# A change to a kernel

A Trainium2 kernel in raw Bass. Each change is traced through the code before it is run; then its result is given, and at the end why.

## The inputs

From the reference program:

~~~python
kernel_name = 'mk_macaron_d1_jaxref_r8_966d9e'
~~~

The reference program's inputs, by name, type and shape:

~~~text
L0_attn_hidden_states: float32 [16, 256, 128]
L0_attn_Wq: float32 [128, 128]
L0_attn_Wk: float32 [128, 128]
L0_attn_Wv: float32 [128, 128]
L0_attn_Wb: float32 [128, 4]
L0_attn_conv_q_w: float32 [128, 4]
L0_attn_conv_k_w: float32 [128, 4]
L0_attn_conv_v_w: float32 [128, 4]
L0_attn_ms_w3: float32 [128, 3]
L0_attn_ms_w15: float32 [128, 15]
L0_attn_ms_w31: float32 [128, 31]
L0_attn_kernel_mix_w: float32 [96, 32]
L0_attn_channel_mixer_w: float32 [128, 128]
L0_attn_fusion_w1: float32 [140, 256]
L0_attn_fusion_b1: float32 [256]
L0_attn_fusion_w2: float32 [256, 12]
L0_attn_fusion_b2: float32 [12]
L0_attn_o_norm_w: float32 [32]
L0_attn_Wo: float32 [128, 128]
L0_ffn_gate_w: float32 [8, 128]
L0_ffn_wi_gate: float32 [8, 512, 128]
L0_ffn_wi_up: float32 [8, 512, 128]
L0_ffn_wo: float32 [8, 128, 512]
~~~

## The kernel

This version passes the check below. Parts that the changes do not touch are left out, as marked.

~~~python
from contextlib import ExitStack
import numpy as np
import concourse.bass as bass
from concourse import mybir
F32 = mybir.dt.float32
F32R = mybir.dt.float32r
BF16 = mybir.dt.bfloat16
U32 = mybir.dt.uint32
ALU = mybir.AluOpType
ACT = mybir.ActivationFunctionType
AX = mybir.AxisListType
P = 128
BATCH, SEQ, D = 16, 256, 128
H, DH = 4, 32
CHUNK = 32
NT = BATCH * SEQ // P
TPP = 4
NPAIR = NT // TPP
PT = TPP * P
NCH = SEQ // CHUNK
QC = P // CHUNK
E, TOPK, F = 8, 2, 512
CAP = int(BATCH * SEQ / E * 1.25)
SLOTS = E * CAP
CT = CAP // P
HALF = CAP // 2
# ... lines 27 to 32 stand in the diff
YB = NT + 2 * TPP
NGRP = NT // GRP
NOUT = 3 * H
LN_EPS, L2_EPS, RMS_EPS = 1e-5, 1e-6, 1e-5
C_ID, C_HEAD, C_UP, C_ONE = 0, 128, 256, 384
C_NEG, C_INC, C_IOTA, C_EYE = 512, 544, 576, 584
C_END = C_EYE + CHUNK * CHUNK
def shape_constants():
    c = np.zeros((P, C_END), np.float32)
    p = np.arange(P)
    c[:, C_ID:C_ID + P] = np.eye(P)
    c[:, C_HEAD:C_HEAD + P] = p[:, None] // DH == p[None, :] // DH
    c[:, C_UP:C_UP + P] = p[:, None] < p[None, :]
    c[:, C_ONE:C_ONE + P] = 1.0
    e = np.arange(CHUNK)
    c[:, C_NEG:C_NEG + CHUNK] = -1.0 * (e[None, :] < p[:, None] % CHUNK)
    c[:, C_INC:C_INC + CHUNK] = p[:, None] % CHUNK <= e[None, :]
# ... lines 50 to 53 left out
    return ap.to_broadcast(list(shape))
class Memory:
    def __init__(self, nc, ctx):
        self.nc, self.ctx = nc, ctx
    def sb(self, name, shape, dt=F32):
        return self.ctx.enter_context(self.nc.sbuf_tensor(name, list(shape), dt))
    def ps(self, name, shape, dt=F32):
        return self.ctx.enter_context(self.nc.psum_tensor(name, list(shape), dt))
    def sem(self, name):
        return self.ctx.enter_context(self.nc.semaphore(name))
def prepare(nc, io, keep):
    with ExitStack() as ctx:
        m = Memory(nc, ctx)
        k = keep
        wqkv = m.sb("wqkv", [P, 3, D])
        taps = m.sb("taps", [P, TAPS, 3 * D])
        ms3, ms15, ms31 = m.sb("ms3", [P, 3]), m.sb("ms15", [P, 15]), m.sb("ms31", [P, 31])
# ... lines 71 to 76 stand in the diff
        pbase = m.ps("pbase", [P, 512])
        loaded, mixed, cleared = m.sem("loaded"), m.sem("mixed"), m.sem("cleared")
        based, wiped, folded = m.sem("based"), m.sem("wiped"), m.sem("folded")
        block = ctx.enter_context(nc.Block())
        loads = [
# ... lines 82 to 88 stand in the diff
        ] + [(onorm[DH * h:DH * h + DH, :], io.onorm.rearrange("(d a) -> d a", a=1)) for h in range(H)]
        @block.sync
        def _(sp):
            for dst, src in loads:
                sp.dma_start(dst, src).then_inc(loaded, 16)
            sp.wait_ge(wiped, 1)
            for h in range(H):
                sp.dma_start(mixT[DH * h:DH * h + DH, 3 * DH * h:3 * DH * h + 3 * DH], io.mixT).then_inc(mixed, 16)
            sp.wait_ge(wiped, 2)
            for c in range(TOPK):
                queue = io.queue[c].rearrange("(p r) d -> p (r d)", p=P)
                for n in range(SLOTS // P // 20):
                    sp.dma_start(queue[:, n * 20 * D:(n + 1) * 20 * D], zero[:]).then_inc(cleared, 16)
                sp.dma_start(io.rows[c][SLOTS:SLOTS + 1, :], zero[0:1, 0:D]).then_inc(cleared, 16)
            sp.wait_ge(cleared, 16 * TOPK * (SLOTS // P // 20 + 1))
        @block.tensor
        def _(pe):
            pe.wait_ge(loaded, 16 * len(loads))
            pe.wait_ge(mixed, 16 * H)
            for s in range(3):
                mm = pe.matmul(pbase[:, s * D:s * D + D], mixT[:, s * D:s * D + D], chan[:], start=True, stop=True)
            mm.then_inc(based, 1)
        @block.vector
        def _(dve):
            dve.memset(mixT[:], 0.0).then_inc(wiped, 1)
            dve.memset(zero[:], 0.0).then_inc(wiped, 1)
            dve.memset(k.eps[:, 0:1], LN_EPS)
            dve.memset(k.eps[:, 1:2], L2_EPS)
            dve.memset(k.eps[:, 2:3], RMS_EPS)
            dve.memset(k.slot[:], 0)
            dve.wait_ge(loaded, 16 * len(loads))
# ... lines 120 to 142 stand in the diff
    def done(self, ins):
        self.n += 1
        ins.then_inc(self.sem, 1)
        self.eng.wait_ge(self.sem, self.base + self.n)
def wait_apart(eng, sem, value, beat):
    eng.wait_ge(sem, value)
    eng.sem_inc(beat, 1)
def layernorm_stats(dve, link, stat, mv, tiles, varied, beat):
    for j, tile in enumerate(tiles):
        last = dve.bn_stats(stat[:, j, :], tile)
    link(last)
    dve.sem_inc(beat, 1)
    for j in range(len(tiles)):
        last = dve.bn_aggr(mv[:, j, :], stat[:, j, :])
    last.then_inc(varied, 1)
def scatter(pool, k, io, j, c, sent):
    pool.indirect_dma_start(io.queue[c], bass.IndirectOffsetOnAxis(ap=k.slot[:, j, c:c + 1], axis=0),
                            k.xn[:, j, :], None, bounds_check=SLOTS - 1, oob_is_err=False).then_inc(sent, 16)
def gather(pool, io, c, slot, dst, got):
    pool.indirect_dma_start(dst, None, io.rows[c], bass.IndirectOffsetOnAxis(ap=slot, axis=0)).then_inc(got, 16)
def route(nc, io, keep, name):
    k = keep
    with ExitStack() as ctx:
        m = Memory(nc, ctx)
        sem = lambda s: m.sem(f"{name}_{s}")
        sb = lambda s, shape, dt=F32: m.sb(f"{name}_{s}", shape, dt)
# ... lines 169 to 171 left out
        xnT = sb("xnT", [P, GRP * P])
# ... lines 173 to 176 left out
        before = sb("before", [P, GRP, TOPK * E], BF16)
# ... lines 178 to 182 left out
        chain, beat = sem("chain"), sem("beat")
        varied, rooted, normed, turned = sem("varied"), sem("rooted"), sem("normed"), sem("turned")
        evac, scored, gapped, powered = sem("evac"), sem("scored"), sem("gapped"), sem("powered")
# ... lines 186 to 194 left out
        def _(dve):
# ... lines 196 to 198 left out
            for g in range(NGRP):
                layernorm_stats(dve, link, stat, mv, [k.x[:, g * GRP + j, :] for j in range(GRP)], varied, beat)
                dve.wait_ge(rooted, g + 1)
                link(dve.reciprocal(rstd[:], std[:]))
                for j in range(GRP):
                    last = dve.tensor_scalar(xn[:, g * GRP + j, :], k.x[:, g * GRP + j, :],
                                             mv[:, j, 0:1], rstd[:, j:j + 1], ALU.subtract, ALU.mult)
# ... lines 206 to 211 left out
                dve.tensor_tensor(gap[:], top[:, :, 1], top[:, :, 0], ALU.subtract).then_inc(gapped, 1)
# ... lines 213 to 226 left out
                link(dve.tensor_tensor(prod[:], ppos[:, 0:GRP * TOPK * E].rearrange("p (a b) -> p a b", b=E),
                                       hot[:].rearrange("p a b c -> p (a b) c"), ALU.mult))
                link(dve.tensor_reduce(pos[:].rearrange("p a b -> p (a b)"), prod[:], AX.X, ALU.add))
                dve.tensor_scalar(valid[:], pos[:], float(CAP), None, ALU.is_lt)
                link(dve.scalar_tensor_tensor(place[:], idx[:], float(CAP), pos[:], ALU.mult, ALU.add))
                link(dve.scalar_tensor_tensor(place[:], place[:], -float(SLOTS), valid[:], ALU.add, ALU.mult))
# ... lines 233 to 237 left out
                link(dve.tensor_tensor(share[:, :, 1], share[:, :, 0], ratio[:], ALU.mult))
                link(dve.scalar_tensor_tensor(k.share[:, g * GRP:(g + 1) * GRP, :], share[:], 0.5, valid[:],
                                              ALU.mult, ALU.mult))
        @block.scalar
        def _(act):
            for g in range(NGRP):
                act.wait_ge(varied, g + 1)
                act.activation(std[:], mv[:, :, 1], ACT.Sqrt, bias=k.eps[:, 0:1]).then_inc(rooted, 1)
                for n in range(2):
                    act.wait_ge(turned, g * 2 + n + 1)
                    act.activation(xnT[:, n * 512:n * 512 + 512], ptr[:, n, :], ACT.Copy).then_inc(evac, 1)
# ... lines 249 to 251 left out
        def _(pe):
            for g in range(NGRP):
                pe.wait_ge(normed, g + 1)
                for n in range(2):
                    for j in range(4):
                        mm = pe.transpose(ptr[:, n, j * P:j * P + P], xn[:, g * GRP + n * 4 + j, :],
                                          k.const[:, C_ID:C_ID + P])
                    mm.then_inc(turned, 1)
                pe.wait_ge(evac, 2 * g + 2)
                for j in range(GRP):
                    mm = pe.matmul(plog[:, j * E:j * E + E], xnT[:, j * P:j * P + P], k.gate[:], start=True, stop=True)
                mm.then_inc(scored, 1)
# ... lines 264 to 277 left out
def experts(nc, io, keep, name):
    k = keep
    with ExitStack() as ctx:
        m = Memory(nc, ctx)
        sem = lambda s: m.sem(f"{name}_{s}")
        sb = lambda s, shape, dt=F32: m.sb(f"{name}_{s}", shape, dt)
        w = k.w
        xs = [sb(f"xs{i}", [P, CT, D]) for i in range(2)]
        xhi, xlo = ([sb(f"x{n}{i}", [P, CAP], F32R) for i in range(2)] for n in ("hi", "lo"))
        whi, wlo = ([sb(f"w{n}{i}", [P, 2, F], F32R) for i in range(2)] for n in ("hi", "lo"))
        sg = [sb(f"sg{i}", [P, HALF]) for i in range(2)]
        hid = [sb(f"hid{i}", [P, FT, CAP]) for i in range(2)]
        rows = [sb(f"rows{i}", [P, CT, D]) for i in range(2)]
# ... lines 291 to 295 left out
        beat = sem("beat")
        wfree, hfree = sem("wfree"), sem("hfree")
        turned, evac, gued, silued = sem("turned"), sem("evac"), sem("gued"), sem("silued")
# ... lines 299 to 307 left out
        def _(sp):
            for par in range(2):
                sp.sem_inc(wgot[par], 16)
            def load(c, e, par, weights=True):
                q = c * E + e
                wait_apart(sp, turned, q + 1, beat)
                sp.dma_start(xs[par][:], io.queue[c][bass.ds(e * CAP, CAP), :].rearrange(
                    "(s p) d -> p s d", p=P)).then_inc(xgot[par], 16)
                if weights:
                    wait_apart(sp, wfree, q - 1, beat)
                    load_expert(sp, io, w[par], e, wgot[par])
            def store(c, e, par):
                q = c * E + e
                wait_apart(sp, rready, 2 * q + 4, beat)
                sp.dma_start(io.rows[c][bass.ds(e * CAP, CAP), :].rearrange("(s p) d -> p s d", p=P),
                             rows[par][:]).then_inc(stored[c][par], 16)
# ... lines 324 to 339 left out
        def _(pe):
            pe.sem_inc(turned, 2)
            def turn(q, par, half):
                pe.wait_ge(xgot[par], 16 * half)
                for s in range(CT):
                    mm = pe.transpose(pt[:, s // 4, (s % 4) * P:(s % 4) * P + P], xs[par][:, s, :],
                                      k.const[:, C_ID:C_ID + P])
                mm.then_inc(turned, 1)
            def down(par, s):
                for f in range(FT):
                    mm = pe.matmul(po[:, s // 4, (s % 4) * P:(s % 4) * P + P], hid[par][:, f, s * P:s * P + P],
                                   w[par][:, 2, f * P:f * P + P], start=(f == 0), stop=(f == FT - 1))
                return mm
            def queue(q, par, half, follow):
                pe.wait_ge(evac, 2 * q + 2)
                pe.wait_ge(split, 4 * q + 4)
                for c in range(2):
                    for f in range(FT):
                        n = c * FT + f
                        pe.wait_ge(hfree, q * NB + n + 1)
                        cols = slice(c * HALF, c * HALF + HALF)
                        fs = slice(f * P, f * P + P)
                        for i, bank in enumerate((pg, pu)):
                            out = bank[n % 2][:, 0:HALF]
                            pe.matmul(out, whi[par][:, i, fs], xlo[par][:, cols], start=True, stop=False)
                            pe.matmul(out, wlo[par][:, i, fs], xhi[par][:, cols], start=False, stop=False)
                            pe.matmul(out, whi[par][:, i, fs], xhi[par][:, cols], start=False,
# ... lines 367 to 374 left out
                for s in range(HALF // P, CT):
                    mm = down(par, s)
                mm.then_inc(downed, 1)
# ... lines 378 to 384 left out
        def _(act):
            def evacuate(q, par):
                act.wait_ge(turned, q + 3)
                act.activation(xhi[par][:, 0:512], pt[:, 0, :], ACT.Copy).then_inc(evac, 1)
                act.activation(xhi[par][:, 512:CAP], pt[:, 1, 0:CAP - 512], ACT.Copy).then_inc(evac, 1)
            def high(par, half, i):
                act.wait_ge(wgot[par], 16 * half)
                act.activation(whi[par][:, i, :], w[par][:, i, :], ACT.Copy).then_inc(rounded, 1)
# ... lines 393 to 409 left out
        def _(dve):
            dve.sem_inc(hfree, 2)
            dve.sem_inc(rready, 2)
            def low_weights(q, par, i):
                dve.wait_ge(rounded, 2 * q + i + 1)
                dve.tensor_tensor(wlo[par][:, i, :], w[par][:, i, :], whi[par][:, i, :], ALU.subtract).then_inc(split, 1)
            def low_rows(q, par):
                dve.wait_ge(evac, 2 * q + 1)
                dve.tensor_tensor(xlo[par][:, 0:512], pt[:, 0, :], xhi[par][:, 0:512], ALU.subtract).then_inc(split, 1)
                dve.wait_ge(evac, 2 * q + 2)
                dve.tensor_tensor(xlo[par][:, 512:CAP], pt[:, 1, 0:CAP - 512], xhi[par][:, 512:CAP],
                                  ALU.subtract).then_inc(split, 1)
            def queue(q, par, follow=True):
                for n in range(NB):
# ... lines 424 to 426 left out
                    dve.tensor_tensor(hid[par][:, f, c * HALF:c * HALF + HALF], sg[n % 2][:],
                                      pu[n % 2][:, 0:HALF], ALU.mult).then_inc(hfree, 1)
# ... lines 429 to 434 left out
            def evacuate(q, par):
                flat = rows[par][:].rearrange("p a b -> p (a b)")
# ... lines 437 to 467 left out
def substitute(eng, link, nmat, inv, prod, first, last):
    for j in range(first, last):
        shape = [P, j + 1, CHUNK - 1 - j]
        part = prod[:, 0:shape[1] * shape[2]].rearrange("p (c i) -> p c i", c=shape[1])
        factor = nmat[:, j + 1:CHUNK, j:j + 1].rearrange("p i j -> p j i")
        link(eng.tensor_tensor(part, bc(inv[:, 0:j + 1, j:j + 1], shape), bc(factor, shape), ALU.mult))
        rest = inv[:, 0:j + 1, j + 1:CHUNK]
        link(eng.tensor_tensor(rest, rest, part, ALU.add))
def project(nc, io, keep):
    k = keep
    G = TPP * H
    with ExitStack() as ctx:
        m = Memory(nc, ctx)
        sem, sb = m.sem, m.sb
        slots = [sb(f"slots{i}", [P, TPP], U32) for i in range(2)]
        got = [sb(f"got{i}", [P, TPP, D]) for i in range(2)]
# ... lines 484 to 490 stand in the diff
        rn = sb("rn", [P, 2 * G])
        qk = sb("qk", [P, TPP, 2 * D])
        kq = sb("kq", [P, 2, PT])
        vpad = [sb(f"vpad{i}", [P, 2, LAGS - 1 + SEQ]) for i in range(2)]
        kb, vb = sb("kb", [P, PT]), sb("vb", [P, PT])
        low, loc = sb("low", [P, G, CHUNK]), sb("loc", [P, G, CHUNK])
        nmat = sb("nmat", [P, CHUNK, CHUNK])
        inv = sb("inv", [P, CHUNK, CHUNK])
        prod = sb("prod", [P, CHUNK * CHUNK])
        px, pk, pv = (m.ps(f"pp{i}", [P, 512]) for i in range(3))
        pq = px
        pm = m.ps("pm", [P, 512])
        pa = m.ps("pa", [P, 4, 512])
# ... lines 504 to 509 stand in the diff
        grammed, masked, weighted, saved = sem("grammed"), sem("masked"), sem("weighted"), sem("saved")
        padded, room, unmasked, factors = sem("padded"), sem("room"), sem("unmasked"), sem("factors")
        convolved, kept = sem("convolved"), sem("kept")
        ngot, inverted, istored, nsaved = sem("ngot"), sem("inverted"), sem("istored"), sem("nsaved")
        block = ctx.enter_context(nc.Block())
        NSAVE = 8
        NG = NPAIR // 2
        SPLIT = 15
        MS_AT = (0, 24, 29, 34, 50, MS)
        @block.gpsimd
        def _(pool):
            def collect_second(t, par):
                wait_apart(pool, indexed, t + 1, beat)
                for j in range(TPP):
                    gather(pool, io, 1, slots[par][:, j:j + 1], got[par][:, j, :], gathered[par])
            def weigh(t):
                pool.wait_ge(masked, t + 1)
                pool.tensor_tensor(low[:], low[:], bc(beta[:].unsqueeze(2), [P, G, CHUNK]),
                                   ALU.mult).then_inc(weighted, 1)
# ... lines 529 to 537 left out
        def _(dve):
# ... lines 539 to 550 left out
            def normalise(link, r, par):
                t = r * 2 + par
                dve.wait_ge(gathered[par], (r + 1) * 16 * TPP)
                tile = lambda j: k.x[:, bass.ds(t * TPP + j, 1), :].rearrange("p a d -> p (a d)")
                index(t + 2, par)
                for c in range(TOPK):
                    for j in range(TPP):
                        row = k.first[:, bass.ds(t * TPP + j, 1), :].rearrange("p a d -> p (a d)") if c == 0 \
                            else got[par][:, j, :]
                        last = dve.scalar_tensor_tensor(tile(j), row, k.share[:, bass.ds(t * TPP + j, 1), c], tile(j),
                                                        ALU.mult, ALU.add)
                    link(last)
                dve.sem_inc(indexed, 1)
                layernorm_stats(dve, link, stat, mv, [tile(j) for j in range(TPP)], varied, beat)
                dve.wait_ge(rooted, t + 1)
                link(dve.reciprocal(rstd[:], std[:]))
                for j in range(TPP):
                    last = dve.tensor_scalar(xn[:, j * D:j * D + D], tile(j), mv[:, j, 0:1], rstd[:, j:j + 1],
                                             ALU.subtract, ALU.mult)
# ... lines 570 to 575 stand in the diff
                dve.tensor_reduce(ss[:], sq[:].rearrange("p a (b c) -> p (a b) c", c=DH), AX.X,
                                  ALU.add).then_inc(summed, 1)
                dve.wait_ge(room, t + 1)
                link(dve.tensor_scalar(beta[:], tanhb[:], 0.5, 0.5, ALU.mult, ALU.add))
                dve.wait_ge(lengths, t + 1)
                link(dve.reciprocal(rn[:], rn[:]))
                for half in (1, 0):
                    part = slice(half * D, half * D + D)
                    dve.tensor_tensor(qk[:, :, part].rearrange("p a (b c) -> p a b c", c=DH),
                                      qkv[:, :, part].rearrange("p a (b c) -> p a b c", c=DH),
                                      bc(rn[:].rearrange("p (a b) -> p a b", a=TPP)[:, :, half * H:half * H + H]
                                         .unsqueeze(3), [P, TPP, H, DH]), ALU.mult).then_inc(scaled, 1)
                dve.wait_ge(turned3, 3 * t + 1)
                dve.tensor_copy(vpad[par][:, :, LAGS - 1:], pv[:].rearrange("p (b c) -> p b c", b=2)).then_inc(moved, 1)
                dve.wait_ge(turned3, 3 * t + 2)
                dve.tensor_copy(kq[:, 0, :], pk[:]).then_inc(moved, 1)
                dve.wait_ge(scaled, 2 * t + 2)
                b3 = bc(beta[:].rearrange("p (a b) -> p a b", a=TPP).unsqueeze(3), [P, TPP, H, DH])
                heads = lambda ap: ap.rearrange("p a (b c) -> p a b c", c=DH)
                dve.tensor_tensor(kb[:].rearrange("p (a b c) -> p a b c", a=TPP, c=DH),
                                  heads(qk[:, :, D:2 * D]), b3, ALU.mult).then_inc(factors, 1)
                dve.tensor_tensor(vb[:].rearrange("p (a b c) -> p a b c", a=TPP, c=DH),
                                  heads(qkv[:, :, 2 * D:3 * D]), b3, ALU.mult).then_inc(factors, 1)
                if ahead:
                    normalise(link, r + par, 1 - par)
                dve.wait_ge(grammed, t + 1)
                gram = lambda i: pa[:, :, 0:TPP * 2 * CHUNK].rearrange(
                    "p h (a g c) -> p h a g c", a=TPP, g=2)[:, :, :, i, :]
                mask = lambda c: bc(k.const[:, c:c + CHUNK].unsqueeze(1).unsqueeze(1), [P, H, TPP, CHUNK])
                to = lambda ap: ap.rearrange("p (a h) c -> p h a c", h=H)
                dve.tensor_tensor(to(low[:]), gram(0), mask(C_NEG), ALU.mult).then_inc(masked, 1)
                link(dve.tensor_tensor(to(loc[:]), gram(1), mask(C_INC), ALU.mult))
                dve.sem_inc(factors, 1)
# ... lines 609 to 615 stand in the diff
            normalise(steps.done, 0, 0)
            for par in range(2):
                pair(steps.done, 0, par, False)
            FIRST, LINKS = 18, 77
            assert steps.n == FIRST, steps.n
            with dve.Fori(1, NG - 1) as r:
                steps = Steps(dve, chain, FIRST + (r - 1) * LINKS)
                for par in range(2):
                    pair(steps.done, r, par, True)
                assert steps.n == LINKS, steps.n
            steps = Steps(dve, chain, FIRST + (NG - 2) * LINKS)
            for par in range(2):
                pair(steps.done, NG - 1, par, True, ahead=(par == 0))
        @block.scalar
        def _(act):
            def keep_ms(t):
                act.wait_ge(convolved, t + 1)
                act.activation(k.ms[:, bass.ds(t * TPP, TPP // 2), :].rearrange("p a b -> p (a b)"), pm[:, 0:SEQ],
                               ACT.Copy).then_inc(kept, 1)
            def root(t):
                act.wait_ge(varied, t + 1)
                act.activation(std[:], mv[:, :, 1], ACT.Sqrt, bias=k.eps[:, 0:1]).then_inc(rooted, 1)
# ... lines 638 to 644 stand in the diff
                    act.activation(tanhb[:, j * H:j * H + H], pa[:, j, 3 * D:3 * D + H], ACT.Tanh,
                                   scale=0.5).then_inc(silued, 1)
                act.wait_ge(silued, (t + 1) * TPP)
                act.activation(sq[:], qkv[:, :, 0:2 * D], ACT.Square).then_inc(squared, 1)
                act.wait_ge(summed, t + 1)
# ... lines 650 to 656 stand in the diff
            root(1)
            with act.Fori(1, NPAIR - 1) as t:
                pair(t)
                root(t + 1)
                keep_ms(t - 1)
            pair(NPAIR - 1)
            for t in (NPAIR - 2, NPAIR - 1):
                keep_ms(t)
        @block.tensor
        def _(pe):
            ident = k.const[:, C_ID:C_ID + P]
            def convolve(t, par, part):
                if part == 0:
                    pe.wait_ge(kept, t + 1)
                for i in range(MS_AT[part], MS_AT[part + 1]):
                    j, lag = i // LAGS, i % LAGS
                    at = LAGS - 1 - lag + j * P
                    mm = pe.matmul(pm[:, j * P:j * P + P], vpad[par][:, 0, at:at + P], k.lag[:, lag, :],
                                   start=(lag == 0), stop=(lag == LAGS - 1))
                if part == len(MS_AT) - 2:
                    mm.then_inc(convolved, 1)
            def pair(t, par, before):
                fill = (lambda part: convolve(t - 1, 1 - par, part)) if before else (lambda part: None)
                fill(0)
                pe.wait_ge(normed, t + 1)
                for j in range(TPP):
# ... lines 683 to 697 stand in the diff
                    mm = pe.transpose(pv[:, j * P:j * P + P], qkv[:, j, 2 * D:3 * D], ident)
                mm.then_inc(turned3, 1)
                fill(3)
                for half, bank in ((1, pk), (0, pq)):
                    pe.wait_ge(scaled, 2 * t + 2 - half)
                    for j in range(TPP):
                        mm = pe.transpose(bank[:, j * P:j * P + P], qk[:, j, half * D:half * D + D], ident)
                    mm.then_inc(turned3, 1)
                fill(4)
                wait_apart(pe, moved, 3 * (t + 1), beat)
                for j in range(TPP):
                    for n in range(QC):
                        at = j * P + n * CHUNK
                        for h in range(H):
                            rows = slice(h * DH, h * DH + DH)
                            mm = pe.matmul(pa[n * CHUNK:n * CHUNK + CHUNK, h, j * 64:j * 64 + 64],
                                           kq[rows, 0, at:at + CHUNK], kq[rows, :, at:at + CHUNK],
                                           start=True, stop=True)
                mm.then_inc(grammed, 1)
            pe.sem_inc(unmasked, 1)
            pair(0, 0, False)
            pair(1, 1, True)
            with pe.Fori(1, NG) as r:
                pair(r * 2, 0, True)
                pair(r * 2 + 1, 1, True)
            for part in range(len(MS_AT) - 1):
                convolve(NPAIR - 1, 1, part)
        @block.sync
        def _(sp):
            def save(t, field, src):
                dst = io.pair[bass.ds(t * P, P), field * PT:field * PT + PT]
                if len(src.shape) == 3:
# ... lines 730 to 737 stand in the diff
                save(t, 1, qk[:, :, D:2 * D])
                wait_apart(sp, moved, 3 * (t + 1), beat)
                save(t, 0, kq[:, 1, :])
                sp.dma_start(io.pair[bass.ds(t * P, P), 7 * PT:7 * PT + SEQ],
                             vpad[par][:, 1, LAGS - 1:]).then_inc(saved, 16)
                wait_apart(sp, factors, 3 * (t + 1), beat)
                save(t, 3, kb[:])
                save(t, 4, vb[:])
                save(t, 5, loc[:].rearrange("p a b -> p (a b)"))
                wait_apart(sp, weighted, t + 1, beat)
                for n in range(QC):
                    dst = io.low[bass.ds((t * QC + n) * G, G), :].rearrange("g (c e) -> c g e", e=CHUNK)
                    sp.dma_start(dst, low[n * CHUNK:n * CHUNK + CHUNK, :, :]).then_inc(nsaved, 16)
                wait_apart(sp, nsaved, (t + 1) * 16 * QC, beat)
                wait_apart(sp, saved, (t + 1) * 16 * NSAVE, beat)
                sp.sem_inc(room, 1)
            def reload(r):
                sp.dma_start(nmat[:].rearrange("p a b -> p (a b)"), io.low[bass.ds(r * P, P), :]).then_inc(ngot, 16)
            def store(r):
                wait_apart(sp, inverted, r + 1, beat)
# ... lines 758 to 771 left out
def attend(nc, io, keep):
    k = keep
    G = TPP * H
    with ExitStack() as ctx:
        m = Memory(nc, ctx)
        sem, sb = m.sem, m.sb
# ... lines 778 to 781 left out
        v, xnT = sb("a_v", [P, TPP, D]), sb("a_xnT", [P, PT])
        vpad = sb("a_vpad", [P, LAGS - 1 + SEQ])
# ... lines 784 to 790 left out
        mix, part = sb("mix", [P, TPP, D]), sb("part", [P, TPP, D])
# ... lines 792 to 798 left out
        chain, rowchain, beat = sem("achain"), sem("rowchain"), sem("abeat")
# ... lines 800 to 802 left out
        padded, convolved = sem("apadded"), sem("aconvolved")
# ... lines 804 to 815 left out
        FILL = Fill(solve=(14, 3, 3), scan=3, start=3, logits=2, read=2, update=2)
        @block.sync
        def _(sp):
# ... lines 819 to 826 left out
            def load_scan(t):
# ... lines 828 to 830 left out
                sp.dma_start(vpad[:, LAGS - 1:], io.pair[bass.ds(t * P, P), 7 * PT:7 * PT + SEQ]).then_inc(scangot, 16)
            def load_gate(t):
                wait_apart(sp, mixed, t + 1, beat)
                load(t, v[:].rearrange("p a b -> p (a b)"), 2, gategot)
                load(t, xnT[:], 6, gategot)
# ... lines 836 to 839 left out
            for first, last in ((1, 2 * LAST), (2 * LAST, NPAIR)):
                with sp.Fori(first, last) as t:
                    wait_apart(sp, solved, t, beat)
                    load_solve(t)
                    load_gate(t - 1)
                    wait_apart(sp, out, t, beat)
# ... lines 846 to 857 left out
        def _(pe):
            ident = k.const[:, C_ID:C_ID + P]
            def solve(j):
                for n in range(QC):
                    rows = slice(n * CHUNK, n * CHUNK + CHUNK)
                    for h in range(H):
                        g, at = j * H + h, j * D + h * DH
                        pe.matmul(po[rows, at:at + DH], inv[rows, g, :], vb[rows, at:at + DH], start=True, stop=True)
                        mm = pe.matmul(pw[h * DH:h * DH + DH, n, j * CHUNK:j * CHUNK + CHUNK],
                                       kb[rows, at:at + DH], inv[rows, g, :], start=True, stop=True)
                return mm
            def outputs(n, b):
                j, rows = 2 * b + n // QC, slice(n % QC * CHUNK, n % QC * CHUNK + CHUNK)
                if n:
                    at = j * P + n % QC * CHUNK
                    pe.matmul(po[rows, j * D:j * D + D], qT[:, at:at + CHUNK], state[b][n % 3][:],
                              start=True, stop=False, skip_group_check=True)
                for h in range(H):
                    col = j * D + h * DH
                    mm = pe.matmul(po[rows, col:col + DH], loc[rows, j * H + h, :],
                                   u[rows, j, h * DH:h * DH + DH], start=(n == 0), stop=True,
                                   skip_group_check=True)
                return mm
            def convolve(first, count):
                for i in range(first, min(first + count, MS)):
                    j, lag = i // LAGS, i % LAGS
                    at = LAGS - 1 - lag + j * P
                    mm = pe.matmul(pm[:, j * P:j * P + P], vpad[:, at:at + P], k.lag[:, lag, :],
                                   start=(lag == 0), stop=(lag == LAGS - 1))
                    if i == MS - 1:
                        mm.then_inc(convolved, 1)
                return min(first + count, MS)
            def step(t, n, at):
                j0, rows = n // QC, slice(n % QC * CHUNK, n % QC * CHUNK + CHUNK)
                for b in range(2):
                    j = 2 * b + j0
                    col = j * P + n % QC * CHUNK
                    if n:
                        pe.wait_ge(stated[b], t * (NCH - 1) + n)
                        pe.matmul(pread[b][rows, 0:D], wT[:, col:col + CHUNK], state[b][n % 3][:],
                                  start=True, stop=True).then_inc(reads[b], 1)
                if n:
                    outputs(n - 1, 0)
                    at = convolve(at, FILL.read)
                for b in range(2):
                    j = 2 * b + j0
                    if n:
                        wait_apart(pe, subbed[b], t * (NCH - 1) + n, beat)
                    if n < NCH - 1:
                        pe.matmul(pstate[b][:, 0:D], kn[rows, j * D:j * D + D], u[rows, j, :],
# ... lines 908 to 910 left out
                at = convolve(at, FILL.start if n == 0 else FILL.update if n < NCH - 1 else MS)
# ... lines 912 to 914 left out
                return at
            def turn_means(q):
                pe.wait_ge(meaned, q + 1)
                for j in range(TPP):
                    mm = pe.transpose(pf[0:NOUT, j * P:j * P + P], mean[:, j, :], ident)
                mm.then_inc(meanturned, 1)
            def hide(q):
                pe.wait_ge(meankept, q + 1)
                pe.wait_ge(gategot, (q + 1) * 16 * GATELOADS)
                for f, bank in enumerate((pf, pg)):
                    if f:
                        pe.wait_ge(added, q + 1)
                    pe.matmul(bank[:], k.w1[:, f * P:f * P + P], xnT[:], start=True, stop=False)
                    pe.matmul(bank[:], k.w1s[:, f * P:f * P + P], meanT[:], start=False,
                              stop=True).then_inc(hidden, 1)
            def logits(q, at):
                pe.wait_ge(gelued, 2 * (q + 1))
                for j in range(TPP):
                    at = convolve(at, FILL.logits)
                    for f in range(2):
                        mm = pe.matmul(pf[:, j * NOUT:j * NOUT + NOUT], hdn[:, f, j * P:j * P + P], k.w2[:, f, :],
                                       start=(f == 0), stop=(f == 1))
                mm.then_inc(gated, 1)
                return at
            def turn_mixture(q):
                pe.wait_ge(scaled, q + 1)
                for j in range(TPP):
                    mm = pe.transpose(pg[:, j * P:j * P + P], mix[:, j, :], ident)
                mm.then_inc(oturned, 1)
            def output(q):
                pe.wait_ge(okept, q + 1)
                for j in range(TPP):
                    mm = pe.matmul(pg[:, j * P:j * P + P], oT[:, j * P:j * P + P], k.wout[:], start=True, stop=True)
                mm.then_inc(done, 1)
            def stage(t, gate, finish):
                pe.wait_ge(solvegot, (t + 1) * 16 * SOLVELOADS)
                wait_apart(pe, outed, 2 * t + 1, beat)
# ... lines 952 to 957 left out
                wait_apart(pe, outed, 2 * t + 2, beat)
                solve(1)
                at = convolve(0, FILL.solve[0])
                solve(2)
                at = convolve(at, FILL.solve[1])
                solve(3).then_inc(solved, 1)
                at = convolve(at, FILL.solve[2])
                if gate:
                    hide(t - 1)
                at = convolve(at, FILL.scan)
                pe.wait_ge(taken, 2 * (t + 1))
                at = step(t, 1, step(t, 0, at))
                if gate:
                    at = logits(t - 1, at)
                for n in range(2, NCH):
                    at = step(t, n, at)
                assert at == MS
# ... lines 975 to 978 left out
            pe.wait_ge(padded, 1)
# ... lines 980 to 990 left out
        def _(dve):
# ... lines 992 to 994 left out
            def means(q):
                dve.wait_ge(outed, 2 * q + 4)
                dve.wait_ge(gategot, (q + 1) * 16 * GATELOADS)
                for i, src in enumerate((ms(q), delta[:], v[:])):
                    last = dve.tensor_reduce(mean[:, :, i * H:i * H + H],
# ... lines 1000 to 1006 left out
            def lower(q, link):
# ... lines 1008 to 1012 left out
                dve.tensor_tensor(lg[:], lg[:], bc(top[:].unsqueeze(2), [P, G, 3]), ALU.subtract).then_inc(lowered, 1)
            def weights(q, link):
# ... lines 1015 to 1017 left out
                link(dve.tensor_tensor(lg[:], lg[:], bc(top[:].unsqueeze(2), [P, G, 3]), ALU.mult))
            def mix_first(q, link):
                dve.tensor_tensor(heads(mix[:]), heads(ms(q)), weight(0), ALU.mult)
                link(dve.tensor_tensor(heads(part[:]), heads(delta[:]), weight(1), ALU.mult))
            def mix_second(q, link):
                link(dve.tensor_tensor(mix[:], mix[:], part[:], ALU.add))
                link(dve.tensor_tensor(heads(part[:]), heads(v[:]), weight(2), ALU.mult))
            def mix_third(q, link):
                link(dve.tensor_tensor(mix[:], mix[:], part[:], ALU.add))
# ... lines 1027 to 1030 left out
            def scale(q, link):
                dve.wait_ge(rooted, q + 1)
                link(dve.reciprocal(rs[:], rs[:]))
                dve.tensor_tensor(heads(mix[:]), heads(mix[:]), bc(rs[:].unsqueeze(2), [P, G, DH]),
                                  ALU.mult).then_inc(scaled, 1)
            gate_parts = ((1, lower), (2, weights), (3, mix_first), (4, mix_second), (5, mix_third), (6, squares),
                          (7, scale))
            def step(t, n):
                j0, rows = n // QC, slice(n % QC * CHUNK, n % QC * CHUNK + CHUNK)
                for b in range(2):
                    if n:
                        dve.wait_ge(reads[b], t * (NCH - 1) + n)
                        dve.tensor_tensor(u[rows, 2 * b + j0, :], u[rows, 2 * b + j0, :], pread[b][rows, 0:D],
                                          ALU.subtract).then_inc(subbed[b], 1)
                for b in range(2):
                    if n < NCH - 1:
                        dve.wait_ge(updated[b], t * (NCH - 1) + n + 1)
                        dve.tensor_tensor(state[b][(n + 1) % 3][:], pstate[b][:, 0:D], k.const[:, C_HEAD:C_HEAD + P],
                                          ALU.mult).then_inc(stated[b], 1)
# ... lines 1050 to 1065 left out
            dve.memset(vpad[:, 0:LAGS - 1], 0.0).then_inc(padded, 1)
# ... lines 1067 to 1077 left out
        def _(act):
            def keep_means(q):
                act.wait_ge(meanturned, q + 1)
                act.activation(meanT[:], pf[0:NOUT, :], ACT.Copy, scale=1.0 / DH).then_inc(meankept, 1)
            def gate(q):
                for f, bank in enumerate((pf, pg)):
# ... lines 1084 to 1092 left out
                act.activation(oT[:], pg[:], ACT.Copy).then_inc(okept, 1)
            def stage(t, with_gate):
# ... lines 1095 to 1097 left out
                act.activation(u[:].rearrange("p a b -> p (a b)"), po[:], ACT.Copy).then_inc(taken, 1)
# ... lines 1099 to 1101 left out
                act.activation(delta[:].rearrange("p a b -> p (a b)"), po[:], ACT.Copy).then_inc(outed, 1)
                act.wait_ge(convolved, t + 1)
                act.activation(k.ms[:, bass.ds(t * TPP + 2, 2), :].rearrange("p a b -> p (a b)"), pm[:, 0:SEQ],
                               ACT.Copy).then_inc(outed, 1)
# ... lines 1106 to 1110 left out
def collect(nc, io, keep):
    k = keep
    with ExitStack() as ctx:
# ... lines 1114 to 1123 left out
        def _(dve):
            for c in range(TOPK):
                for g in range(NGRP):
                    if c:
                        dve.wait_ge(gathered[g], GRP * 16)
                        dve.wait_ge(added, (g + 1) * GRP)
                    for j in range(g * GRP, (g + 1) * GRP):
                        row = second[:, j, :] if c else k.first[:, j, :]
                        dve.scalar_tensor_tensor(k.x[:, j, :], row, k.share[:, j, c:c + 1], k.x[:, j, :],
                                                 ALU.mult, ALU.add).then_inc(added, 1)
        @block.sync
        def _(sp):
            dst = io.out.rearrange("(n p) d -> p n d", p=P)
            for t in range(NPAIR):
                sp.wait_ge(added, NT + (t + 1) * TPP)
                sp.dma_start(dst[:, t * TPP:(t + 1) * TPP, :], k.x[:, t * TPP:(t + 1) * TPP, :]).then_inc(stored, 16)
            sp.wait_ge(stored, 16 * NPAIR)
class Kept:
    def __init__(self, m):
# ... lines 1143 to 1150 stand in the diff
        self.wout = m.sb("wout", [P, D])
        self.lag = m.sb("lag", [P, LAGS, D])
        self.eps = m.sb("eps", [P, 3])
        self.count = m.sb("count", [P, TOPK * E])
        self.slot = m.sb("slot", [P, YB, TOPK], U32)
        self.share = m.sb("share", [P, NT, TOPK])
        self.upper, self.ones = m.sb("upper", [P, P], BF16), m.sb("ones", [P, P], BF16)
        self.xn = m.sb("xn", [P, NT, D])
        self.first = m.sb("first", [P, NT, D])
        self.w = [m.sb(f"expert{i}", [P, 3, F]) for i in range(2)]
        self.ms = m.sb("ms", [P, NT, D])
class Dram:
    def __init__(self, nc, arrays):
        def given(n):
            v = arrays[n]
            return nc.dram_tensor(n + "_in", v.shape, mybir.dt.from_np(v.dtype), kind="ExternalInput").ap()
        def scratch(n, *shape):
            return nc.dram_tensor(n, shape, F32, kind="Internal").ap()
        self.x, self.const, self.gate, self.wexp = given("x"), given("const"), given("gate"), given("wexp")
        self.wqkv, self.taps, self.wb = given("wqkv"), given("taps"), given("wb")
        self.ms3, self.ms15, self.ms31 = given("ms3"), given("ms15"), given("ms31")
# ... lines 1172 to 1174 left out
        self.out = nc.dram_tensor("out", (BATCH * SEQ, D), F32, kind="ExternalOutput").ap()
        self.queue = [scratch(f"queue{c}", SLOTS, D) for c in range(TOPK)]
        self.rows = [scratch(f"rows{c}", SLOTS + 1, D) for c in range(TOPK)]
        self.pair = scratch("pair", NPAIR * P, 7 * PT + SEQ)
        self.low = scratch("low_dram", BATCH * H * NCH, CHUNK * CHUNK)
        self.inv = scratch("inv_dram", BATCH * H * NCH, CHUNK * CHUNK)
# ... lines 1181 to 1191 left out
def layouts(inputs):
    a = {n: np.asarray(v) for n, v in inputs.items()}
    at = lambda n: a["L0_attn_" + n]
    ff = lambda n: a["L0_ffn_" + n]
    wo = ff("wo").transpose(0, 2, 1).reshape(E, FT, P, D).transpose(0, 2, 1, 3).reshape(E, P, F)
    out = {
        "x": at("hidden_states").reshape(BATCH * SEQ, D),
# ... lines 1199 to 1202 left out
        "wqkv": np.stack([at("Wq"), at("Wk"), at("Wv")], axis=1),
        "taps": np.stack([at("conv_q_w").T, at("conv_k_w").T, at("conv_v_w").T], axis=1).reshape(-1),
        "wb": at("Wb"), "ms3": at("ms_w3"), "ms15": at("ms_w15"), "ms31": at("ms_w31"),
        "mixT": at("kernel_mix_w").T, "chan": at("channel_mixer_w"),
        "w1": at("fusion_w1"), "b1": at("fusion_b1").reshape(2, P).T, "w2": at("fusion_w2"), "b2": at("fusion_b2"),
        "onorm": at("o_norm_w"), "wo": at("Wo"),
# ... lines 1209 to 1212 left out
def kernel(**inputs):
# ... lines 1214 to 1219 left out
    return r.results[0]["out"].reshape(BATCH, SEQ, D)
~~~

## The check

Each version is built for the chip and then run in the instruction-level simulator with its race detector on. The run must end, and the outputs must be finite and agree with the reference within bounds. A version can fail by a data race, a semaphore race, a deadlock, NaN or inf, wrong values, a read of memory that it has not written, or a refusal by the build. The simulator fills memory that was never written with NaN and refuses most reads of bytes that still belong to an earlier tile. The race detector takes semaphore waits and drains, with what follows from them, as order. Queue order serves between TensorE's matmuls and transposes, except in the row-tile case below; on another engine it does not order a compute instruction's write after an earlier compute instruction's read, whatever the distance. It also counts as data races, when nothing orders them, two engines on one PSUM bank and 32-partition quadrant, reads included; two matmuls from different row tiles of one tiling mode into one bank and quadrant; and two Pool instructions in which different Q7 cores both read or both write the same 16 partitions, the cores being counted from each operand's start partition. A wait on an engine's compute instruction covers its earlier compute instructions. Most reads of SBUF or PSUM bytes last written under another tensor's name are refused, padding included.

## Change 1, to the kernel above

~~~diff
--- before.py
+++ after.py
@@ -27,6 +27,7 @@
 FT = F // P
 TAPS = 4
 PAD = TAPS - 1
+QKVB = 3 * D + H
 LAGS = 31
 MS = SEQ // P * LAGS
 GRP = 8
@@ -71,6 +72,8 @@
         mixT = m.sb("mixT", [P, 3 * D])
         chan = m.sb("chan", [P, D])
         base = m.sb("base", [P, 3, D])
+        wb = m.sb("wb", [P, H])
+        wtap = m.sb("wtap", [P, TAPS, QKVB])
         wo_raw = m.sb("wo_raw", [P, D])
         onorm = m.sb("onorm", [P, 1])
         zero = m.sb("zero", [P, 20 * D])
@@ -82,7 +85,7 @@
             (k.x[:], io.x.rearrange("(n p) d -> p n d", p=P)),
             (k.const[:], io.const), (k.gate[:], io.gate), (wqkv[:], io.wqkv),
             (taps[:].rearrange("p a b -> p (a b)"), io.taps.partition_broadcast(P)),
-            (k.wb[:], io.wb), (ms3[:], io.ms3), (ms15[:], io.ms15), (ms31[:], io.ms31),
+            (wb[:], io.wb), (ms3[:], io.ms3), (ms15[:], io.ms15), (ms31[:], io.ms31),
             (chan[:], io.chan), (k.w1[:], io.w1[0:D, :]), (k.w1s[:], io.w1[D:D + NOUT, :]),
             (k.b1[:], io.b1), (k.w2[:], io.w2.rearrange("(f p) n -> p f n", p=P)),
             (k.b2[:], io.b2.partition_broadcast(P)), (wo_raw[:], io.wo),
@@ -120,23 +123,29 @@
             dve.tensor_copy(k.upper[:], k.const[:, C_UP:C_UP + P])
             dve.tensor_copy(k.ones[:], k.const[:, C_ONE:C_ONE + P])
             for j in range(TAPS):
-                dve.tensor_tensor(k.wtap[:, j, :], taps[:, j, :], wqkv[:].rearrange("p a b -> p (a b)"), ALU.mult)
+                dve.tensor_tensor(wtap[:, j, 0:3 * D], taps[:, j, :], wqkv[:].rearrange("p a b -> p (a b)"), ALU.mult)
+            dve.memset(wtap[:, 0:PAD, 3 * D:], 0.0)
+            dve.tensor_copy(wtap[:, PAD, 3 * D:], wb[:]).then_inc(folded, 1)
+            dve.wait_ge(folded, 1)
+            dve.tensor_copy(k.tap_hi[:], wtap[:]).then_inc(folded, 1)
+            dve.wait_ge(folded, 2)
+            dve.tensor_tensor(k.tap_lo[:], wtap[:], k.tap_hi[:], ALU.subtract)
             dve.tensor_scalar(k.wout[:], wo_raw[:], onorm[:, 0:1], None, ALU.mult)
             dve.wait_ge(based, 1)
             dve.tensor_copy(base[:].rearrange("p a b -> p (a b)"), pbase[:, 0:3 * D]).then_inc(folded, 1)
-            dve.wait_ge(folded, 1)
+            dve.wait_ge(folded, 3)
             for lag in range(LAGS):
                 dve.tensor_scalar(k.lag[:, lag, :], base[:, 2, :], ms31[:, 30 - lag:31 - lag], None,
                                   ALU.mult).then_inc(folded, 1)
-            dve.wait_ge(folded, 1 + LAGS)
+            dve.wait_ge(folded, 3 + LAGS)
             for lag in range(15):
                 dve.scalar_tensor_tensor(k.lag[:, lag, :], base[:, 1, :], ms15[:, 14 - lag:15 - lag],
                                          k.lag[:, lag, :], ALU.mult, ALU.add).then_inc(folded, 1)
-            dve.wait_ge(folded, 1 + LAGS + 15)
+            dve.wait_ge(folded, 3 + LAGS + 15)
             for lag in range(3):
                 dve.scalar_tensor_tensor(k.lag[:, lag, :], base[:, 0, :], ms3[:, 2 - lag:3 - lag],
                                          k.lag[:, lag, :], ALU.mult, ALU.add).then_inc(folded, 1)
-            dve.wait_ge(folded, 1 + LAGS + 18)
+            dve.wait_ge(folded, 3 + LAGS + 18)
 class Steps:
     def __init__(self, eng, sem, base=0):
         self.eng, self.sem, self.base, self.n = eng, sem, base, 0
@@ -484,7 +493,8 @@
         stat, mv = sb("stat", [P, TPP, 6]), sb("mv", [P, TPP, 2])
         std, rstd = sb("std", [P, TPP]), sb("rstd", [P, TPP])
         xn = sb("pxn", [P, PT])
-        xnT = sb("xnT", [P, 2, PAD + SEQ])
+        xnT = sb("xnT", [P, 2, SEQ])
+        xhi, xlo = (sb(f"px{n}", [P, 2, PAD + SEQ], F32R) for n in ("hi", "lo"))
         qkv = sb("qkv", [P, TPP, 3 * D])
         tanhb, beta = sb("tanhb", [P, G]), sb("beta", [P, G])
         sq, ss = sb("sq", [P, TPP, 2 * D]), sb("ss", [P, 2 * G])
@@ -504,6 +514,7 @@
         chain, beat = sem("chain"), sem("beat")
         gathered = [sem(f"gathered{i}") for i in range(2)]
         indexed, varied = sem("indexed"), sem("varied")
+        remained = sem("remained")
         rooted, normed, turned, evac = sem("rooted"), sem("normed"), sem("turned"), sem("evac")
         projected, silued, squared, summed = sem("projected"), sem("silued"), sem("squared"), sem("summed")
         lengths, scaled, turned3, moved = sem("lengths"), sem("scaled"), sem("turned3"), sem("moved")
@@ -570,6 +581,8 @@
                 last.then_inc(normed, 1)
             def pair(link, r, par, invert, ahead=True):
                 t = r * 2 + par
+                dve.wait_ge(evac, 2 * t + 2)
+                dve.tensor_tensor(xlo[:, :, PAD:], xnT[:], xhi[:, :, PAD:], ALU.subtract).then_inc(remained, 1)
                 if invert:
                     invert_part(link, r, par)
                 dve.wait_ge(squared, t + 1)
@@ -609,7 +622,8 @@
                 dve.sem_inc(unmasked, 1)
             for par in range(2):
                 index(par, par).then_inc(indexed, 1)
-            dve.memset(xnT[:, :, 0:PAD], 0.0).then_inc(padded, 1)
+            for part in (xhi, xlo):
+                dve.memset(part[:, :, 0:PAD].bitcast(F32), 0.0).then_inc(padded, 1)
             for par in range(2):
                 dve.memset(vpad[par][:, :, 0:LAGS - 1], 0.0).then_inc(padded, 1)
             steps = Steps(dve, chain)
@@ -638,7 +652,9 @@
             def pair(t):
                 act.wait_ge(turned, t + 1)
                 act.wait_ge(room, t + 1)
-                act.activation(xnT[:, :, PAD:], px[:].rearrange("p (b c) -> p b c", b=2), ACT.Copy).then_inc(evac, 1)
+                rows = px[:].rearrange("p (b c) -> p b c", b=2)
+                act.activation(xhi[:, :, PAD:], rows, ACT.Copy).then_inc(evac, 1)
+                act.activation(xnT[:], rows, ACT.Copy).then_inc(evac, 1)
                 for j in range(TPP):
                     act.wait_ge(projected, t * TPP + j + 1)
                     act.activation(qkv[:, j, :], pa[:, j, 0:3 * D], ACT.Silu)
@@ -650,7 +666,7 @@
                 act.activation(rn[:], ss[:], ACT.Sqrt, bias=k.eps[:, 1:2]).then_inc(lengths, 1)
                 act.wait_ge(turned3, 3 * t + 3)
                 act.activation(kq[:, 1, :], pq[:], ACT.Copy).then_inc(moved, 1)
-            act.wait_ge(padded, 3)
+            act.wait_ge(padded, 4)
             act.sem_inc(kept, 1)
             root(0)
             pair(0)
@@ -683,15 +699,16 @@
                     mm = pe.transpose(px[:, j * P:j * P + P], xn[:, j * D:j * D + D], ident)
                 mm.then_inc(turned, 1)
                 fill(1)
-                pe.wait_ge(evac, t + 1)
+                pe.wait_ge(remained, t + 1)
                 pe.wait_ge(unmasked, t + 1)
                 for j in range(TPP):
                     at = (j % 2) * P
                     for tap in range(TAPS):
-                        pe.matmul(pa[:, j, 0:3 * D], xnT[:, j // 2, at + tap:at + tap + P], k.wtap[:, tap, :],
-                                  start=(tap == 0), stop=(tap == TAPS - 1))
-                    pe.matmul(pa[:, j, 3 * D:3 * D + H], xnT[:, j // 2, at + PAD:at + PAD + P], k.wb[:],
-                              start=True, stop=True).then_inc(projected, 1)
+                        cols = slice(at + tap, at + tap + P)
+                        for i, (x, w) in enumerate(((xhi, k.tap_hi), (xhi, k.tap_lo), (xlo, k.tap_hi))):
+                            mm = pe.matmul(pa[:, j, 0:QKVB], x[:, j // 2, cols], w[:, tap, :],
+                                           start=(tap == 0 and i == 0), stop=(tap == TAPS - 1 and i == 2))
+                    mm.then_inc(projected, 1)
                 fill(2)
                 pe.wait_ge(silued, (t + 1) * TPP)
                 for j in range(TPP):
@@ -730,8 +747,8 @@
                     dst = dst.rearrange("p (a b) -> p a b", a=src.shape[1])
                 sp.dma_start(dst, src).then_inc(saved, 16)
             def pair(t, par):
-                wait_apart(sp, evac, t + 1, beat)
-                save(t, 6, xnT[:, :, PAD:])
+                wait_apart(sp, evac, 2 * t + 2, beat)
+                save(t, 6, xnT[:])
                 wait_apart(sp, silued, (t + 1) * TPP, beat)
                 save(t, 2, qkv[:, :, 2 * D:3 * D])
                 wait_apart(sp, scaled, 2 * (t + 1), beat)
@@ -1143,8 +1160,7 @@
         self.x = m.sb("x", [P, NT, D])
         self.const = m.sb("const", [P, C_END])
         self.gate = m.sb("gate", [P, E])
-        self.wb = m.sb("wb", [P, H])
-        self.wtap = m.sb("wtap", [P, TAPS, 3 * D])
+        self.tap_hi, self.tap_lo = (m.sb(f"tap_{n}", [P, TAPS, QKVB], F32R) for n in ("hi", "lo"))
         self.w1, self.w1s = m.sb("w1", [P, 2 * D]), m.sb("w1s", [NOUT, 2 * D])
         self.b1 = m.sb("b1", [P, 2])
         self.w2, self.b2 = m.sb("w2", [P, 2, NOUT]), m.sb("b2", [P, NOUT])
~~~

### Trace

1. The diff, in order.
- QKVB = 3·128 + 4 = 388 is added.
- `prepare` gains `wb` and `wtap` [P,4,388]; the load of `io.wb` moves from `k.wb` to `wb`.
- The fold on VectorE writes `k.tap_hi` and `k.tap_lo`; the `folded` counts move from 1 to 3.
- `project`: `xnT` loses its pad columns, and `xhi`/`xlo` [P,2,259] F32R and the semaphore `remained` are new.
- VectorE `pair` begins with a wait on `evac` and a subtraction into `xlo`; the pad memset goes to two buffers.
- ScalarE evacuates `px` twice and waits `padded` 4.
- PE waits `remained` and runs 12 matmuls per tile into `pa[:, j, 0:388]`.
- SP waits `evac` 2t+2 and saves `xnT[:]`.
- `Kept` swaps `wb` and `wtap` for the two tap tensors.

2. Is `wtap` complete before its copy? Four `tensor_tensor` write columns 0:384 of taps 0..3. `dve.memset(wtap[:, 0:PAD, 3 * D:], 0.0)` writes 384:388 of taps 0..2, and `tensor_copy(wtap[:, PAD, 3 * D:], wb[:])` writes tap 3 and increments `folded`. All 4×388 elements are written. The wait for 1 covers the earlier instructions of the engine. `wb` and `taps` stand behind `wait_ge(loaded, 16 * len(loads))`, and the list keeps its length.

3. `folded` by count: wtap 1, `tap_hi` 2, then `tap_lo` reads after `wait_ge(folded, 2)`. `base` brings 3, the waits follow with 3, 34, 49, 52. The increments are 3 + 31 + 15 + 3 = 52. The final wait of 52 covers `tap_lo`, an earlier instruction without its own increment. `folded` is incremented only by VectorE, so no value can be met by another engine.

4. Does the merged matmul give the same numbers? Before, q/k/v summed four taps and beta used `xnT` at `at + PAD`. Now tap 3 reads columns `at + 3`, the same place, with `wb`, and taps 0..2 contribute zero to 384:388. The three products hi·hi, hi·lo and lo·hi leave out only lo·lo. For j=0: batch 0, at=0, columns 0..130 over the taps; j=1: 128..258, the last of 259; j=3: batch 1, 128..258. No overrun. Does the rounding by `tensor_copy` into F32R match what the subtraction assumes? The remainder is taken against the stored `tap_hi`, so any rounding at that write is compensated.

5. PSUM shape and flags: 388 fp32 = 1552 bytes, inside the 2 KiB bank of each `pa` j. `start` is true only at tap 0, i 0; that clears the bank's bits and the other 11 accumulate, as the Trainium skill's PSUM page has it. One group per bank now stands where two stood. `mm.then_inc(projected, 1)` is on the twelfth, once per j, matching `t * TPP + j + 1`. ScalarE reads columns 0:384 and 384:388 of bank j while PE is in another bank.

6. Are the operands legal? Both matmul operands are F32R, as the expert phase already pairs them. Moving count 388 and stationary count 128 are even; a stationary start of an odd element count is a multiple of 4 bytes. The Trainium skill's SBUF page requires only a multiple of the element size. `memset` goes through `.bitcast(F32)` onto an F32R tensor; the tensor name stays `pxhi`/`pxlo`. Whether the builder demands that each writer of an F32R operand write that dtype, the Trainium skill does not say. Zero is the same in both. This stays a residual doubt for the build.

7. Who writes each byte of `xhi`/`xlo` before PE reads? Pads: VectorE memsets, before any `remained`. Body of `xhi`: ScalarE, `evac` 2t+1. Body of `xlo`: VectorE after `wait_ge(evac, 2 * t + 2)`. PE waits `remained` t+1, from which the wait on `evac` and the memsets follow. At t=0: evac 2, remained 1; at t=15: 32, 17→ the wait 16; at t=31: evac 64, remained 32.

8. Correction to step 7: at t=15 `remained` is 16 and its wait is 16.

9. Overwrites in trip t+1. ScalarE writes `xhi` after `turned` t+2, whose transposes follow PE's matmuls of trip t on the same engine, and PE had waited `remained` t+1, so VectorE's read of trip t is past too. `xnT` is also read by SP's save; `wait_ge(room, t + 2)` follows SP's wait on `saved`. VectorE writes `xlo` after `evac` 2t+4, hence after the same matmuls. Both ScalarE reads of `px` end before PE gets `remained`, and the later `pq` transposes into that bank come after it. VectorE subtracts from `xnT` in SBUF, so it does not touch the bank.

10. Can the earlier VectorE wait close a cycle? `evac` 2t+2 needs `turned` t+1 (from `normed` t+1, made by `normalise` in VectorE pair t−1) and `room` t+1, thus SP's pair t−1. That needs `factors` 3t, `weighted` t, `moved` 3t and stores, all fed by pair t−1. PE's `fill(0)` needs `kept` t, from ScalarE's `keep_ms(t-2)` after `root(t)`; also pair t−1. At t=0 no fill runs before the transposes.

What changes is that `invert_part` now comes after this wait. SP's `store(r)` waits `inverted`. It could block only if SP placed `store(r-1)` ahead of finishing pair 2r; the loop of SP is left out. Before the change VectorE waited on `squared`, itself behind `evac`, later in the same pair. The printed lines show no cycle.

11. `padded`: two memsets plus two for `vpad` make 4, and ScalarE waits 4. `steps.n` is untouched, since the subtraction does not go through `link`, so `FIRST` 18 and `LINKS` 77 hold. SP's `save(t, 6, xnT[:])` sends [P,2,256], 512 columns, which fits PT.

12. Space: `Kept` grows by about 6.1 KiB, and comes to about 114 KiB per partition. `experts` adds about 59 KiB in the printed buffers, `project` about 55 KiB. Against about 208 KiB there is ample room. `k.wtap` and `k.wb` have no other use in the printed lines.

13. Weighing: no data hazard remains open. The riskiest new access is PE's read of `xlo` and `xhi`, closed by `pe.wait_ge(remained, t + 1)` behind `dve.wait_ge(evac, 2 * t + 2)`. Lesser doubts are a build check on the bitcast memset and the unseen SP order. The forecast is that the version will pass.

Verdict before the run: it passes the check (chance of passing: 79 in 100).

### Result

The version passed the check.

## Why change 1 passed

A near version was refused by the build:

~~~text
AssertionError: memset: ap has dtype dt.float32r, which MEMSET cannot write (the compiler back end fails NEFF generation with NCC_IXCG864, an ISA check); memset a float32 bitcast of the access pattern instead, ap.bitcast(dt.float32), which fills it with the constant's float32 bits (a float32r matmul truncates the low 12 mantissa bits of whatever the tile holds)
  line 1228, in build: program(nc, Dram(nc, arrays))
  line 1203, in program: project(nc, io, keep)
  line 548, in project: @block.vector
  line 626, in _: dve.memset(part[:, :, 0:PAD], 0.0).then_inc(padded, 1)
~~~

From that version to this one:

~~~diff
--- before.py
+++ after.py
@@ -624,5 +624,5 @@
                 index(par, par).then_inc(indexed, 1)
             for part in (xhi, xlo):
-                dve.memset(part[:, :, 0:PAD], 0.0).then_inc(padded, 1)
+                dve.memset(part[:, :, 0:PAD].bitcast(F32), 0.0).then_inc(padded, 1)
             for par in range(2):
                 dve.memset(vpad[par][:, :, 0:LAGS - 1], 0.0).then_inc(padded, 1)
~~~

The place where this change broke most easily is the zero fill of the pad columns. The old `xnT` was an F32 tensor, and its pad took a plain memset. The new `xhi` and `xlo` are declared with `F32R`, because both feed the float32r matmuls against `k.tap_hi` and `k.tap_lo`.

The near version wrote `dve.memset(part[:, :, 0:PAD], 0.0)`, and the build stopped there: the access pattern "has dtype dt.float32r, which MEMSET cannot write". The passing version differs in that one line, `dve.memset(part[:, :, 0:PAD].bitcast(F32), 0.0).then_inc(padded, 1)`. The rule comes from the message, which also names the bitcast as the legal form. The fill value is zero, so the truncation of low mantissa bits that the message mentions alters nothing.

The other risk is order. PE reads both tensors behind `pe.wait_ge(remained, t + 1)`. That increment comes from the VectorE subtraction, which itself stands behind `dve.wait_ge(evac, 2 * t + 2)` and after the pad memsets. The one wait therefore covers the ScalarE writes to `xhi`, the VectorE write to `xlo` and the pads. The pass in the simulator agrees; a chip run is not run.

The trace in hindsight. The forecast was right. Step 6 met the deciding line and noticed the `.bitcast(F32)`, but left it as "a residual doubt for the build" about writers of F32R operands; it did not know that MEMSET cannot write float32r, so the bitcast is what admits the line.

Step 7 is false at "at t=15: 32, 17": `remained` rises once per pair, so its count would be 16 there, as step 8 corrects. Steps 7 and 8 also name trips that do not exist: `NT` is 32 and `NPAIR = NT // TPP` is 8, so the last trip is t=7, where `evac` is 16 and `remained` is 8, not the 64 and 32 of "t=31". The waits are written in t, so the argument holds with the right range.

Step 10 rested partly on the left-out SP loop and step 6 on unknown builder behaviour; the result settles both, no deadlock and no refusal. The space total in step 12 counted only printed buffers; the build accepted it. The ordering in steps 7 and 9 closes the real hazards by the printed waits.

To carry over. When a buffer that is filled by memset becomes float32r to feed a matmul, check that the memset writes through a float32 bitcast, and that the matmul's wait covers every engine that writes the buffer.
